# Ordering of TensorE transposes against ScalarE reads of the shared transpose bank in pass A of the two-pass fused kernel

A Trainium2 kernel in raw Bass, reviewed for correctness before it was run.

## The reference

~~~python
import numpy as np
import jax
import jax.numpy as jnp
def _softmax(x, axis=-1):
    return jax.nn.softmax(x, axis=axis)
def _gelu(x):
    return jax.nn.gelu(x, approximate=True)
def _silu(x):
    return jax.nn.silu(x)
def _sigmoid(x):
    return jax.nn.sigmoid(x)
def _layernorm(x, axis=-1, eps=1e-05):
    m = jnp.mean(x, axis=axis, keepdims=True)
    v = jnp.var(x, axis=axis, keepdims=True)
    return (x - m) / jnp.sqrt(v + eps)
def _scatter_add(tgt, idx, src, axis=0):
    return tgt.at[idx].add(src)
def _segment_sum(src, seg, n):
    return jax.ops.segment_sum(src, seg, n)
kernel_name = 'mk_flamingo_gated_d2_seqx_r4_d2bd43'
def setup_inputs(seed: int=0):
    np.random.seed(seed)
    _w = jnp.asarray
    def _rec_inputs():
        import jax
        import jax.numpy as jnp
        _rk = jax.random.key(seed)
        x = -0.0002928 + 1 * jax.random.normal(jax.random.fold_in(_rk, 1), (128, 128, 256), jnp.float32)
        _lenS = 128 - jax.random.randint(jax.random.fold_in(_rk, 7), (128,), 0, max(1, 128 // 4) + 1, jnp.int32)
        _lenS2 = 128 - jax.random.randint(jax.random.fold_in(_rk, 8), (128,), 0, max(1, 128 // 4) + 1, jnp.int32)
        _ctx_1024P = jax.random.normal(jax.random.fold_in(_rk, 11), (128, 16, 256), jnp.float32)
        _ctx_1024c = jax.random.dirichlet(jax.random.fold_in(_rk, 511), 0.3 * jnp.ones((16,), jnp.float32), (128, 128))
        _ctx_1024t = jnp.einsum('bsk,bkd->bsd', _ctx_1024c, _ctx_1024P)
        _ctx_1024t = _ctx_1024t * jax.lax.rsqrt(jnp.mean(jnp.square(_ctx_1024t)) + 1e-12) * 0.953939
        ctx_1024 = -1.39393e-06 + 0.999914 * (_ctx_1024t + 0.3 * jax.random.normal(jax.random.fold_in(_rk, 611), (128, 128, 256), jnp.float32))
        _validS = jnp.arange(128)[None, :] < _lenS[:, None]
        _validS2 = jnp.arange(128)[None, :] < _lenS2[:, None]
        _causal = jnp.tril(jnp.ones((128, 128), dtype=bool))
        mask_BxSxS2_ik1 = jnp.where(jnp.broadcast_to(_validS2[:, None, :], (128, 128, 128)), 1, 0).astype(jnp.int32)
        _g = jax.random.normal(jax.random.fold_in(_rk, 9001), (2, 2), jnp.float32)
        _g = jnp.sign(_g) * jnp.maximum(jnp.abs(_g), 1.0) + (_g == 0) * 1.0
        g_xattn = _g[0]
        g_ffn = _g[1]
        return (x, ctx_1024, mask_BxSxS2_ik1, g_xattn, g_ffn)
    x, ctx_1024, mask_BxSxS2_ik1, g_xattn, g_ffn = _rec_inputs()
    def _L0_xattn_setup():
        import jax, jax.numpy as jnp
        import numpy as np
        HEADS = 16
        key = jax.random.key(seed)
        k1, k2, k3 = jax.random.split(key, 3)
        B, S, D = (2, 512, 256)
        return {'query': jax.random.normal(k1, (B, S, D), dtype=jnp.float32), 'key': jax.random.normal(k2, (B, S, D), dtype=jnp.float32), 'value': jax.random.normal(k3, (B, S, D), dtype=jnp.float32)}
    _L0_xattn_all = _L0_xattn_setup()
    _L0_xattn_in = {k: v for k, v in _L0_xattn_all.items() if k in ()}
    del _L0_xattn_all
    def _L0_ffn_setup():
        import jax, jax.numpy as jnp
        import numpy as np
        FEATURES = 256
        D_IN = 256
        def fp8_gemm_optimized(x, input_scale, kernel, kernel_scale):
            s_in = input_scale[0]
            s_k = kernel_scale[0]
            x_q = (x.astype(jnp.float32) / s_in).astype(jnp.float8_e4m3fn)
            k_q = (kernel.astype(jnp.float32) / s_k).astype(jnp.float8_e4m3fn)
            y = jnp.dot(x_q.astype(jnp.float32), k_q.astype(jnp.float32), preferred_element_type=jnp.float32)
            return y * (s_in * s_k)
        key = jax.random.key(seed)
        kx, kk, kb = jax.random.split(key, 3)
        x = jax.random.normal(kx, (4, 2048, D_IN), dtype=jnp.float32)
        limit = np.sqrt(6.0 / (D_IN + FEATURES)).astype(np.float32)
        kernel = jax.random.uniform(kk, (D_IN, FEATURES), dtype=jnp.float32, minval=-limit, maxval=limit).astype(jnp.bfloat16)
        input_scale = jnp.ones((1,), dtype=jnp.float32)
        kernel_scale = jnp.ones((1,), dtype=jnp.float32)
        bias = jnp.zeros((FEATURES,), dtype=jnp.bfloat16)
        return {'x': x, 'kernel': kernel, 'input_scale': input_scale, 'kernel_scale': kernel_scale, 'bias': bias}
    _L0_ffn_all = _L0_ffn_setup()
    _L0_ffn_in = {k: v for k, v in _L0_ffn_all.items() if k in ('kernel', 'input_scale', 'kernel_scale', 'bias')}
    del _L0_ffn_all
    def _L1_xattn_setup():
        import jax, jax.numpy as jnp
        import numpy as np
        INPUT_DIM = 256
        HEADS = 16
        D_K = INPUT_DIM // HEADS
        B, S = (4, 512)
        key = jax.random.key(seed)
        ks = jax.random.split(key, 12)
        scale = 1.0 / np.sqrt(INPUT_DIM)
        inp = {'q': jax.random.normal(ks[0], (B, S, INPUT_DIM), jnp.float32), 'k': jax.random.normal(ks[1], (B, S, INPUT_DIM), jnp.float32), 'v': jax.random.normal(ks[2], (B, S, INPUT_DIM), jnp.float32), 'mask': jax.random.randint(ks[3], (B, S, S), 0, 2, jnp.int32), 'Wq': jax.random.normal(ks[4], (INPUT_DIM, INPUT_DIM), jnp.float32) * scale, 'bq': jnp.zeros((INPUT_DIM,), jnp.float32), 'Wk': jax.random.normal(ks[5], (INPUT_DIM, INPUT_DIM), jnp.float32) * scale, 'bk': jnp.zeros((INPUT_DIM,), jnp.float32), 'Wv': jax.random.normal(ks[6], (INPUT_DIM, INPUT_DIM), jnp.float32) * scale, 'bv': jnp.zeros((INPUT_DIM,), jnp.float32), 'Wo': jax.random.normal(ks[7], (INPUT_DIM, INPUT_DIM), jnp.float32) * scale, 'bo': jnp.zeros((INPUT_DIM,), jnp.float32)}
        return inp
    _L1_xattn_all = _L1_xattn_setup()
    _L1_xattn_in = {k: v for k, v in _L1_xattn_all.items() if k in ('Wq', 'bq', 'Wk', 'bk', 'Wv', 'bv', 'Wo', 'bo')}
    del _L1_xattn_all
    def _L1_ffn_setup():
        import jax, jax.numpy as jnp
        import numpy as np
        EPS = 1e-05
        THRESHOLD = 0.7
        QMAX = 127.0
        def _fake_quant_act(x):
            scale = jnp.maximum(jnp.max(jnp.abs(x)), 1e-08) / QMAX
            q = jnp.round(jnp.clip(x / scale, -QMAX, QMAX)) * scale
            return x + jax.lax.stop_gradient(q - x)
        def _ternary_quant_weight(w):
            absw = jnp.abs(w)
            delta = THRESHOLD * jnp.mean(absw)
            mask = (absw > delta).astype(w.dtype)
            alpha = jnp.sum(absw * mask) / jnp.maximum(jnp.sum(mask), 1.0)
            wq = alpha * jnp.sign(w) * mask
            return w + jax.lax.stop_gradient(wq - w)
        key = jax.random.key(seed)
        k1, k2 = jax.random.split(key)
        B, S, D_IN, D_OUT = (4, 2048, 256, 256)
        x = jax.random.normal(k1, (B, S, D_IN), dtype=jnp.float32)
        weight = jax.random.normal(k2, (D_OUT, D_IN), dtype=jnp.float32) * np.sqrt(2.0 / D_IN)
        gamma = jnp.ones((D_IN,), dtype=jnp.float32)
        beta = jnp.zeros((D_IN,), dtype=jnp.float32)
        return {'x': x, 'weight': weight, 'gamma': gamma, 'beta': beta}
    _L1_ffn_all = _L1_ffn_setup()
    _L1_ffn_in = {k: v for k, v in _L1_ffn_all.items() if k in ('weight', 'gamma', 'beta')}
    del _L1_ffn_all
    return {'x': x, 'ctx_1024': ctx_1024, 'mask_BxSxS2_ik1': mask_BxSxS2_ik1, 'g_xattn': g_xattn, 'g_ffn': g_ffn, 'L0_ffn_kernel': _L0_ffn_in['kernel'], 'L0_ffn_input_scale': _L0_ffn_in['input_scale'], 'L0_ffn_kernel_scale': _L0_ffn_in['kernel_scale'], 'L0_ffn_bias': _L0_ffn_in['bias'], 'L1_xattn_Wq': _L1_xattn_in['Wq'], 'L1_xattn_bq': _L1_xattn_in['bq'], 'L1_xattn_Wk': _L1_xattn_in['Wk'], 'L1_xattn_bk': _L1_xattn_in['bk'], 'L1_xattn_Wv': _L1_xattn_in['Wv'], 'L1_xattn_bv': _L1_xattn_in['bv'], 'L1_xattn_Wo': _L1_xattn_in['Wo'], 'L1_xattn_bo': _L1_xattn_in['bo'], 'L1_ffn_weight': _L1_ffn_in['weight'], 'L1_ffn_gamma': _L1_ffn_in['gamma'], 'L1_ffn_beta': _L1_ffn_in['beta']}
def reference(x, ctx_1024, mask_BxSxS2_ik1, g_xattn, g_ffn, L0_ffn_kernel, L0_ffn_input_scale, L0_ffn_kernel_scale, L0_ffn_bias, L1_xattn_Wq, L1_xattn_bq, L1_xattn_Wk, L1_xattn_bk, L1_xattn_Wv, L1_xattn_bv, L1_xattn_Wo, L1_xattn_bo, L1_ffn_weight, L1_ffn_gamma, L1_ffn_beta):
    import jax
    import jax.numpy as jnp
    def _L0_xattn_ref(query, key, value):
        import jax, jax.numpy as jnp
        import numpy as np
        HEADS = 16
        B, S, D = query.shape
        H = HEADS
        dh = D // H
        q = query.reshape(B, S, H, dh)
        k = key.reshape(B, S, H, dh)
        v = value.reshape(B, S, H, dh)
        scale = 1.0 / jnp.sqrt(jnp.asarray(dh, dtype=query.dtype))
        scores = jnp.einsum('bqhd,bkhd->bhqk', q, k) * scale
        probs = jax.nn.softmax(scores, axis=-1)
        out = jnp.einsum('bhqk,bkhd->bqhd', probs, v)
        return out.reshape(B, S, D)
    def _L0_ffn_ref(x, kernel, input_scale, kernel_scale, bias):
        import jax, jax.numpy as jnp
        import numpy as np
        FEATURES = 256
        D_IN = 256
        def fp8_gemm_optimized(x, input_scale, kernel, kernel_scale):
            s_in = input_scale[0]
            s_k = kernel_scale[0]
            x_q = (x.astype(jnp.float32) / s_in).astype(jnp.float8_e4m3fn)
            k_q = (kernel.astype(jnp.float32) / s_k).astype(jnp.float8_e4m3fn)
            y = jnp.dot(x_q.astype(jnp.float32), k_q.astype(jnp.float32), preferred_element_type=jnp.float32)
            return y * (s_in * s_k)
        dtype = jnp.bfloat16
        x = x.astype(dtype)
        orig_shape = x.shape
        x2 = x.reshape(-1, x.shape[-1])
        y = fp8_gemm_optimized(x2, input_scale, kernel, kernel_scale)
        y = y.astype(dtype) + bias
        return y.reshape(orig_shape[:-1] + (FEATURES,))
    def _L1_xattn_ref(q, k, v, mask, Wq, bq, Wk, bk, Wv, bv, Wo, bo):
        import jax, jax.numpy as jnp
        import numpy as np
        INPUT_DIM = 256
        HEADS = 16
        D_K = INPUT_DIM // HEADS
        B, S = (4, 512)
        bs = q.shape[0]
        def proj(x, W, b):
            return (x @ W.T + b).reshape(bs, -1, HEADS, D_K).transpose(0, 2, 1, 3)
        qh, kh, vh = (proj(q, Wq, bq), proj(k, Wk, bk), proj(v, Wv, bv))
        scores = jnp.einsum('bhqd,bhkd->bhqk', qh, kh) / jnp.sqrt(jnp.float32(D_K))
        scores = jnp.where(mask[:, None] == 0, jnp.float32(-1000000000.0), scores)
        attn = jax.nn.softmax(scores, axis=-1)
        ctx = jnp.einsum('bhqk,bhkd->bhqd', attn, vh)
        concat = ctx.transpose(0, 2, 1, 3).reshape(bs, -1, INPUT_DIM)
        return concat @ Wo.T + bo
    def _L1_ffn_ref(x, weight, gamma, beta):
        import jax, jax.numpy as jnp
        import numpy as np
        EPS = 1e-05
        THRESHOLD = 0.7
        QMAX = 127.0
        def _fake_quant_act(x):
            scale = jnp.maximum(jnp.max(jnp.abs(x)), 1e-08) / QMAX
            q = jnp.round(jnp.clip(x / scale, -QMAX, QMAX)) * scale
            return x + jax.lax.stop_gradient(q - x)
        def _ternary_quant_weight(w):
            absw = jnp.abs(w)
            delta = THRESHOLD * jnp.mean(absw)
            mask = (absw > delta).astype(w.dtype)
            alpha = jnp.sum(absw * mask) / jnp.maximum(jnp.sum(mask), 1.0)
            wq = alpha * jnp.sign(w) * mask
            return w + jax.lax.stop_gradient(wq - w)
        mu = jnp.mean(x, axis=-1, keepdims=True)
        var = jnp.mean(jnp.square(x - mu), axis=-1, keepdims=True)
        xn = (x - mu) * jax.lax.rsqrt(var + EPS) * gamma + beta
        xq = _fake_quant_act(xn)
        wq = _ternary_quant_weight(weight)
        return jnp.einsum('bsi,oi->bso', xq, wq)
    x = x + jnp.tanh(g_xattn[0]) * _L0_xattn_ref(_layernorm(x, axis=-1), ctx_1024, ctx_1024)
    x = x + jnp.tanh(g_ffn[0]) * _L0_ffn_ref(_layernorm(x, axis=-1), L0_ffn_kernel, L0_ffn_input_scale, L0_ffn_kernel_scale, L0_ffn_bias)
    x = x + jnp.tanh(g_xattn[1]) * _L1_xattn_ref(_layernorm(x, axis=-1), ctx_1024, ctx_1024, mask_BxSxS2_ik1, L1_xattn_Wq, L1_xattn_bq, L1_xattn_Wk, L1_xattn_bk, L1_xattn_Wv, L1_xattn_bv, L1_xattn_Wo, L1_xattn_bo)
    x = x + jnp.tanh(g_ffn[1]) * _L1_ffn_ref(_layernorm(x, axis=-1), L1_ffn_weight, L1_ffn_gamma, L1_ffn_beta)
    return x
_drawn_inputs = setup_inputs
def setup_inputs(seed=0):
    import zlib
    import numpy as np
    out = dict(_drawn_inputs(seed))
    spreads = {'g_ffn': (-1.0, 0.2),
     'L0_ffn_bias': (0.0, 0.1),
     'L1_xattn_bq': (0.0, 0.515),
     'L1_xattn_bk': (0.0, 0.8),
     'L1_xattn_bv': (0.0, 0.1),
     'L1_xattn_bo': (0.0, 0.1),
     'L1_ffn_gamma': (1.0, 0.2),
     'L1_ffn_beta': (0.0, 0.1)}
    factors = {}
    for name, (base, spread) in spreads.items():
        noise = np.random.default_rng([zlib.crc32(name.encode()), seed]).standard_normal(out[name].shape)
        drawn = base * np.exp(spread * noise) if base else spread * noise
        out[name] = jnp.asarray(drawn.astype(out[name].dtype))
    for name, factor in factors.items():
        out[name] = (out[name] * factor).astype(out[name].dtype)
    return out
~~~

## The kernel before

This version failed with a data race:

~~~text
PsumBankConflict: PSUM bank conflict (core 0): PE WRITE(bank_t1) and the earlier Activation READ(bank_t1) both use PSUM bank 5, partitions 0-31, and nothing orders them: the earlier instruction is Activation instruction #60 and engine PE is only synchronized with Activation instructions through #59. Two engines may not access one 2048-byte PSUM bank within the same 32-partition quadrant at the same time, reads included and whether or not their bytes overlap (here partitions 0-127 on Activation and 0-127 on PE): the bank is one single-ported RAM per partition and the hardware does not arbitrate. On trn2 the NEFF runs to completion and NRT reports TRAINIUM_NC_ERROR_TYPE_PSUM_COLLISION (NRT_EXEC_COMPLETED_WITH_ERR, code 1004), a colliding read can return corrupted data and a colliding Activation or DVE write is mostly dropped; measured for every pairing of a PE write, an Activation read or write and a DVE read or write in one block, clean across quadrants and across banks. Order the two with a semaphore wait, or put them on different banks. (neuron-cc's scheduler fences such pairs, in a pass concourse does not run; Tile serializes the accesses to each PSUM bank.)
Prior Instruction I-5791 : ACT Activation wait:S[a_fq_Td]>=1 out=[dt.bfloat16@ff_qT2_set:[[512, 128], [1, 512]]] in=[dt.bfloat16@bank_t1_set+512:[[1024, 128], [1, 512]], 0, 747690747629015200000000000000000000, 0] func=ActivationFunctionType.Copy  update:S[a_fq_out]++1
[cut]
~~~

Parts that the change does not touch are left out, as marked.

~~~python
from contextlib import ExitStack
import concourse.bass as bass
from concourse import mybir
FP32 = mybir.dt.float32
BF16 = mybir.dt.bfloat16
I32 = mybir.dt.int32
U32 = mybir.dt.uint32
ALU = mybir.AluOpType
ACT = mybir.ActivationFunctionType
AX = mybir.AxisListType
P = 128
D = 256
H = 16
DH = D // H
G = 4
HG = H // G
DC = D // P
VW = DH + 1
RING = 4
UNROLL = 2 * RING
EPS = 1e-5
SCALE = float(DH) ** -0.5
MASKED = -float(2 ** 100)
ROUND = 1.5 * 2.0 ** 23
# ... lines 25 to 29 left out
EXPONENT = 0x7F800000
QMAX = 127.0
THRESHOLD = 0.7
def build(nc, x, ctx, mask, g_xattn, g_ffn, f8_kernel, in_scale, kernel_scale, f8_bias,
          wq, bq, wk, bk, wv, bv, wo, bo, w_tern, gamma, beta, out):
    NB = x.shape[0]
# ... lines 36 to 42 left out
    with stack:
        def sb(name, shape, dt):
            return stack.enter_context(nc.sbuf_tensor(name, shape, dt))
        def ps(name, shape, dt):
            return stack.enter_context(nc.psum_tensor(name, shape, dt))
        def sem(name):
            return stack.enter_context(nc.semaphore(name))
        X = sb("X", [P, NB * D], FP32)
# ... lines 51 to 70 left out
        U = [sb(f"U{n}", [P, 4, P], FP32)[:, :, :] for n in range(RING)]
        UM = [sb(f"UM{n}", [P, 4, 2, P], FP32)[:, :, :, :] for n in range(RING)]
# ... lines 73 to 80 left out
        V = [sb(f"V{n}", [P, H, VW], FP32) for n in range(RING)]
# ... lines 82 to 135 left out
        CONSTS = 19
# ... lines 137 to 180 left out
        a_fq_Td = sem("a_fq_Td")
        a_fq_out = sem("a_fq_out")
        a_fy_made = sem("a_fy_made")
        a_y_out = sem("a_y_out")
# ... lines 185 to 229 left out
        A_LO, A_HI = -7, NB + 9
        A_ALONE = NB - 1
        AB = A_ALONE + 7
        B_ALONE = A_HI - AB
        B_LO, B_HI = -7, NB + 8
# ... lines 235 to 439 left out
        def _(act):
# ... lines 441 to 457 left out
            def step_a(i, k, live):
                odd = k % 2 == 1
                if odd and live(2):
                    normed(a_xn[1], i + 2, (k // 2 + 1) % 2, 3).then_inc(a_xn_made, 1)
                if not odd and live(-5):
                    normed(ff_xy[:, 1, :], i - 5, (k + 7) // 2 % 2, 1).then_inc(a_fx_made, 1)
                if live(-2):
# ... lines 465 to 489 left out
                if odd and live(-5):
                    if live(-7):
                        act.wait_ge(a_ff_scaled, (i - 7) // 2 + 1)
                    normed(ff_xy[:, 0, :], i - 5, k // 2 % 2, 0)
                if not odd and live(2):
                    normed(a_xn[0], i + 2, (k // 2 + 1) % 2, 2).then_inc(a_xn_made, 1)
                if not odd and live(-8):
                    act.wait_ge(a_fq_Td, (i - 8) // 2 + 1)
                    nc.scalar.activation(ff_qT2[:, :, :].rearrange("p c t -> p (c t)"), bank_tb[1][:, 4 * P:8 * P],
                                         ACT.Copy, scale=F8_UP).then_inc(a_fq_out, 1)
            def exp_seed(ring):
                return nc.scalar.activation(exp_pair[:, :, :, :].rearrange("p i h t -> p (i h) t"),
                                            mask_T[ring].rearrange("p (o t) -> p o t", o=1).broadcast_to([P, H // 2, P]),
                                            ACT.Copy)
            def step_b(i, k, live):
                odd = k % 2 == 1
                if live(5) and not live(4):
                    act.wait_ge(b_primed, 1)
                if live(-2):
# ... lines 509 to 514 left out
                if live(-2):
                    act.wait_ge(b_probs_made, 2 * (i - 2) + 1)
                    exp_seed(k % 2).then_inc(b_exp_seeded, 1)
                if not odd and live(4):
                    act.wait_ge(b_n1_made, (i + 4) // 2 + 1)
                    for n in range(2):
# ... lines 521 to 570 left out
        def _(vec):
# ... lines 572 to 673 left out
            def step_a(i, k, live):
# ... lines 675 to 680 left out
                if live(5):
                    vec.wait_ge(*x_landed(i + 5))
                    n_bn = a_stat_of(v.bn_stats(st6[:, :], xs(i + 5)))
                if odd and (live(5) or live(-3)) and (live(1) or live(-7)) and not live(0):
                    vec.wait_ge(a_stats_got, (i + 1) // 2 + 1)
                if live(5):
                    vec.wait_ge(a_stats, n_bn)
                    a_stat_of(v.bn_aggr(a_stat[:, s, 2 + n, :], st6[:, :]))
                if odd and live(-7):
                    vec.wait_ge(a_fx_made, (i - 7) // 2 + 1)
                    v.tensor_scalar(a_t, ff_xy[:, :, :].rearrange("p b n -> p (b n)"), scales[:, 2:3],
                                    None, ALU.mult).then_inc(a_ff_scaled, 1)
                if not odd and live(-8):
                    if live(-10) and not live(0):
                        vec.wait_ge(a_fq_Td, (i - 10) // 2 + 1)
                    vec.wait_ge(a_grid_added, (i - 8) // 2 + 1)
# ... lines 697 to 706 left out
                if odd and live(-7):
                    vec.wait_ge(a_ff_scaled, (i - 7) // 2 + 1)
                    n_e = mine(v.tensor_scalar(a_e.bitcast(U32), a_t.bitcast(U32), EXPONENT, None, ALU.bitwise_and))
                if not odd and live(-10):
                    vec.wait_ge(a_y_out, (i - 10) // 2 + 1)
                    n_y = mine(v.tensor_tensor(y, y, f8_bias_bc[:, :].rearrange("p (b n) -> p b n", b=1)
                                               .broadcast_to([P, 2, D]), ALU.add))
                if live(-3):
                    vec.wait_ge(a_x_added, i - 2)
                    n_bn = a_stat_of(v.bn_stats(st6f[:, :], xs(i - 3)))
                if odd and live(-7):
                    settle(n_e)
                    v.tensor_scalar(a_e, a_e, F8_LEAST, F8_ROUND, ALU.max, ALU.mult).then_inc(a_grid_made, 1)
                if not odd and live(-10):
                    settle(n_y)
                    v.scalar_tensor_tensor(xs2(i - 10), y.rearrange("p b n -> p (b n)"), gate[:, 2:3],
                                           xs2(i - 10), ALU.mult, ALU.add).then_inc(a_y_used, 1)
                if live(-3):
                    vec.wait_ge(a_stats, n_bn)
                    a_stat_of(v.bn_aggr(a_stat[:, s, n, :], st6f[:, :]))
            def max_seed(ring):
                return v.tensor_copy(max_pair[:, :, :, :].rearrange("p i h t -> p (i h) t"),
                                     mask_b[ring].rearrange("p (o t) -> p o t", o=1).broadcast_to([P, H // 2, P]))
            def step_b(i, k, live):
                odd = k % 2 == 1
                s, n = (k + 1) // 2 % 2, (k + 1) % 2
                if live(5) and not live(4):
                    vec.wait_ge(b_primed, 1)
                if live(-4):
                    vec.wait_ge(b_y_made, i - 3)
                    v.scalar_tensor_tensor(xs(i - 4), bank_m[:, D:2 * D], gate[:, 1:2], xs(i - 4),
                                           ALU.mult, ALU.add).then_inc(b_y_added, 1)
                if live(-5):
                    vec.wait_ge(b_y_added, i - 4)
                    n_f = b_stat_of(v.bn_stats(st6_b[n][:, 6:12], xs(i - 5)))
                if live(7):
                    n_bn = b_stat_of(v.bn_stats(st6_b[n][:, 0:6], xs(i + 7)))
                if live(0):
                    vec.wait_ge(b_max_scores, 2 * i + 1)
                    n_max = mine(max_of(0, k % 2))
                    settle(n_max)
                    max_seed(k % RING).then_inc(b_max_seeded, 1)
                if live(-3):
                    vec.wait_ge(b_attn_back, i - 2)
                    mine(v.reciprocal(rden[:, :], bank_oh[:, :, DH]))
                    settle()
                    attn_scaled().then_inc(b_attn_normed, 1)
                if live(1):
                    vec.wait_ge(*mask_landed(i + 1))
                    v.tensor_scalar(mask_b[(k + 1) % RING], mask_i[(k + 1) % 2], 0.0, MASKED,
                                    ALU.is_equal, ALU.mult).then_inc(b_mask_made, 1)
                def biased(pair, part):
                    return v.tensor_tensor(pair.rearrange("p c b t -> p c (b t)"),
                                           bank_t[0][:, :].rearrange("p (c n) -> p c n", c=DC),
                                           bqk_T[:, part * DC:(part + 1) * DC].rearrange("p (c o) -> p c o", o=1)
                                           .broadcast_to([P, DC, 2 * P]), ALU.add)
                if odd and live(1) or not odd and live(2):
                    vec.wait_ge(b_qk_proj, i + 3)
                    (biased(k_pair[(k + 1) // 2 % RING], 1) if odd else biased(q_pair[(k + 2) // 2 % 2], 0))\
                        .then_inc(b_qk_made, 1)
                if odd and (live(7) or live(-5)) and (live(3) or live(-9)) and not live(0):
                    vec.wait_ge(b_stats_got, (i + 3) // 2 + 1)
                if live(-5):
                    vec.wait_ge(b_stats, n_f)
                    b_stat_of(v.bn_aggr(a_stat[:, s, n, :], st6_b[n][:, 6:12]))
                if live(7):
                    vec.wait_ge(b_stats, n_bn)
                    b_stat_of(v.bn_aggr(a_stat[:, s, 2 + n, :], st6_b[n][:, 0:6]))
                if live(-8):
                    vec.wait_ge(b_n2_scaled, i - 7)
                    v.tensor_reduce(col(absmax, i - 8), n2[(k + 1) % 2], axis=AX.X, op=ALU.max,
                                    apply_absolute_value=True).then_inc(b_n2_used, 1)
                if live(0):
                    vec.wait_ge(b_max_scores, 2 * i + 2)
                    max_of(1, k % 2).then_inc(b_max_made, 1)
                if live(1):
                    vec.wait_ge(b_mask_made, i + 2)
                    if live(0):
                        vec.wait_ge(b_max_made, i + 1)
                    max_seed((k + 1) % RING).then_inc(b_max_seeded, 1)
            both_passes(step_a, step_b, edge)
            vec.wait_ge(b_n2_used, NB)
            v.tensor_reduce(nmax[:, 0:1], absmax[:, :], axis=AX.X, op=ALU.max).then_inc(scale_in, 1)
            vec.wait_ge(scale_all, 1)
            mine(v.tensor_scalar(nmax[:, 2:3], nmax[:, 1:2], 1e-8, 1.0 / QMAX, ALU.max, ALU.mult))
            settle()
            mine(v.reciprocal(nmax[:, 3:4], nmax[:, 2:3]))
            mine(v.tensor_tensor(nmax[:, 4:5], nmax[:, 2:3], alpha[:, :], ALU.mult))
            settle()
            mine(v.tensor_scalar(rstd4[:, :], rstd4[:, :], nmax[:, 3:4], None, ALU.mult))
            mine(v.tensor_scalar(shift4[:, :], shift4[:, :], nmax[:, 3:4], None, ALU.mult))
            mine(v.tensor_scalar(gb_T[:, 1, :], gb_T[:, 1, :], nmax[:, 3:4], None, ALU.mult))
            settle()
            vec.drain().then_inc(pass_end, 1)
            vec.wait_ge(pass_end, 5)
            def step_c(i, k, live):
                if live(0):
                    vec.wait_ge(c_out, i + 1)
                    v.tensor_scalar(c_qT[k].rearrange("p c b t -> p (c b t)"), c_f[k].rearrange("p c b t -> p (c b t)"),
                                    ROUND, ROUND, ALU.add, ALU.subtract).then_inc(c_q_made, 1)
                if live(-1):
                    vec.wait_ge(c_y_made, i)
                    v.scalar_tensor_tensor(xs2(2 * i - 2), bank_y[(k + 3) % RING],
                                           nmax[:, 4:5], xs2(2 * i - 2), ALU.mult, ALU.add).then_inc(c_x_done, 1)
                if live(3):
                    v.tensor_scalar(c_x[(k + 3) % RING][:, D:2 * D], xs(2 * i + 7), col(rstd4, 2 * i + 7),
                                    col(shift4, 2 * i + 7), ALU.mult, ALU.add).then_inc(c_normed_v, 1)
            steps_c(step_c, -3, NB // 2 + 1)
        @block.tensor
        def _(pe):
            pe.wait_ge(ident_made, 2)
            pe.wait_ge(weights_in, 16 * 5)
            mm = nc.tensor.matmul
            def weight_T(n):
                w = X[:, (NB - 10 + 2 * n) * D:(NB - 8 + 2 * n) * D]
                for ic in range(DC):
                    for oc in range(DC):
                        last = nc.tensor.transpose(
                            bank_t[n % 2][:, (ic * DC + oc) * P:(ic * DC + oc + 1) * P],
                            w[:, oc * D + ic * P:oc * D + (ic + 1) * P], identf[:, :])
                last.then_inc(set_w_T, 1)
            for n in range(4):
                if n >= 2:
                    pe.wait_ge(set_w_out, n - 1)
                weight_T(n)
            pe.wait_ge(tern_sum, 1)
            mm(bank_m[:, 0:1], ones, nmax[:, 0:1], start=True, stop=True).then_inc(tern_tot, 1)
            pe.wait_ge(tern_sum, 2)
            mm(bank_m[:, 1:3], ones, nmax[:, 3:5], start=True, stop=True).then_inc(tern_tot, 1)
            pe.wait_ge(set_w_out, 4)
            weight_T(4)
            pe.wait_ge(bv_made, 1)
            for c in range(DC):
                last = mm(max_pair[:, 0, 0:2, :].rearrange("p h t -> p (h t)"), bv_cols[:, c, :], woT[:, c, :],
                          start=c == 0, stop=c == DC - 1)
            last.then_inc(bv_out, 1)
            pe.wait_ge(setup_done, 1)
            def attn_transposes():
                for g in range(G):
                    last = nc.tensor.transpose(bank_o[:, g * P:(g + 1) * P], attn_T[:, g, :], identf[:, :])
                return last
            def add_shift(n, ring, start, masked=0):
                for r in (2 * (1 - n), 2 * (1 - n) + 1):
                    if r == 3 and masked:
                        pe.wait_ge(a_masked, masked)
                    last = mm(exp_pair[:, r % 2, :, :], ones_b[32 * r:32 * r + 32, :],
                              sh_T[ring][32 * r:32 * r + 32, :], start=start, stop=False, skip_group_check=True)
                return last
            def max_mm(r, c, now, start):
                return mm(max_pair[:, r % 2, 2 * c:2 * c + 2, :], now[0][32 * r:32 * r + 32, c, :],
                          now[1][32 * r:32 * r + 32, c, :, :], start=start, stop=True, skip_group_check=True)
            def exp_mm(r, c, before):
                return mm(exp_pair[:, r % 2, 2 * c:2 * c + 2, :], before[0][32 * r:32 * r + 32, c, :],
                          before[1][32 * r:32 * r + 32, c, :, :], start=False, stop=True, skip_group_check=True)
            def weigh(k4, n, c, j):
                r, e = 2 * n + j // 2, j % 2
                return mm(bank_o[32 * j:32 * j + VW, (2 * c + n) * P:(2 * c + n + 1) * P],
                          V[k4][:, 8 * c + 2 * r + e, :], a_probs[n][:, r % 2 * HG + 2 * c + e, :],
                          start=True, stop=True)
            def fill_a(i, n, k, live):
                now = (U[k % RING][:, 0:DC], UM[k % RING][:, DC:2 * DC])
                before = (U[(k + 2) % RING][:, DC:2 * DC], UM[(k + 2) % RING][:, 0:DC])
                lo, hi = 2 * n, 2 * (1 - n)
                if live(-2):
                    if n == 1:
                        pe.wait_ge(a_probs_made, 2 * (i - 2) + 1)
                    elif live(-3):
                        pe.wait_ge(a_probs_made, 2 * (i - 3) + 2)
                    add_shift(n, k % 2, True, i + 1 if live(0) and n == 0 else 0)
                elif live(0):
                    pe.wait_ge(a_masked, i + 1)
                for c in range(DC):
                    if live(0):
                        if c == 0 and n + 2 * i > 0:
                            pe.wait_ge(a_max_made, 2 * i + n)
                        max_mm(lo, c, now, True)
                        last = max_mm(lo + 1, c, now, True)
                        if c == DC - 1:
                            last.then_inc(a_max_scores, 1)
                    if live(-2):
                        exp_mm(hi, c, before)
                        last = exp_mm(hi + 1, c, before)
                        if c == DC - 1:
                            last.then_inc(a_scores, 1)
            def step_a(i, k, live):
                odd = k % 2 == 1
                fill_a(i, 0, k, live)
                if live(-3):
                    if not live(-2):
                        pe.wait_ge(a_probs_made, 2 * (i - 3) + 2)
                    for c in range(DC):
                        for j in range(HG):
                            last = weigh((k + 1) % RING, 0, c, j)
                    last.then_inc(a_attn_made, 1)
                if live(1):
                    s = (k + 1) % RING
                    pe.wait_ge(a_xn_made, i + 2)
                    for n in range(DC):
                        nc.tensor.transpose(bank_t[0][:, n * P:(n + 1) * P], a_xn[(k + 1) % 2][:, n * P:(n + 1) * P],
                                            identf[:, :])
                    pe.wait_ge(*ctx_landed(i + 1, 0))
                    for n in range(DC):
                        last = nc.tensor.transpose(bank_t[0][:, (DC + n) * P:(DC + n + 1) * P],
                                                   a_ctx[s][:, n * P:(n + 1) * P], identf[:, :])
                    last.then_inc(a_in_Td, 1)
                if live(-1):
                    pe.wait_ge(a_shift_made, i)
                    for b in range(4):
                        last = nc.tensor.transpose(bank_tb[1][:, b * P:(b + 1) * P], sh[:, b * P:(b + 1) * P],
                                                   ident[:, :])
                    last.then_inc(a_shift_Td, 1)
                if odd and live(-9):
                    pe.wait_ge(a_fq_out, (i - 9) // 2 + 1)
                    for b in range(2):
                        for c in range(DC):
                            last = mm(bank_m[:, b * D:(b + 1) * D], ff_qT2[:, DC * b + c, :], f8_w[:, c, :],
                                      start=c == 0, stop=c == DC - 1)
                    last.then_inc(a_fy_made, 1)
                if live(-3):
                    pe.wait_ge(a_attn_out, i - 2)
                    attn_transposes().then_inc(a_attn_back, 1)
                fill_a(i, 1, k, live)
                if live(-2):
                    if live(-3):
                        pe.wait_ge(a_attn_normed, i - 2)
                    if not live(0):
                        pe.wait_ge(a_v_made, i - 1)
                if live(-1) and not live(-2):
                    pe.wait_ge(a_shift_out, i)
                if live(-2):
                    for c in range(DC):
                        for j in range(HG):
                            if live(-1) and c == 0 and j == 1:
                                pe.wait_ge(a_shift_out, i)
                            weigh((k + 2) % RING, 1, c, j)
                if not odd and live(-8):
                    pe.wait_ge(a_fq_made, (i - 8) // 2 + 1)
                    for n in range(2 * DC):
                        last = nc.tensor.transpose(bank_tb[1][:, (4 + n) * P:(5 + n) * P],
                                                   ff_qq[:, n // DC, n % DC * P:(n % DC + 1) * P], ident[:, :])
                    last.then_inc(a_fq_Td, 1)
            def fill_b(i, n, k, live):
                now = (qT[k % RING], k_eo[k % 2])
                before = (kT[(k + 6) % UNROLL], q_eo[(k + 2) % RING])
                lo, hi = 2 * n, 2 * (1 - n)
                for c in range(DC):
                    if live(0):
                        if c == 0:
                            pe.wait_ge(b_max_seeded, 2 * i + n + 1)
                        max_mm(lo, c, now, False)
                        last = max_mm(lo + 1, c, now, False)
                        if c == DC - 1:
                            last.then_inc(b_max_scores, 1)
                    if live(-2):
                        if c == 0:
                            pe.wait_ge(b_exp_seeded, 2 * (i - 2) + n + 1)
                        exp_mm(hi, c, before)
                        exp_mm(hi + 1, c, before)
                if live(-2):
                    add_shift(n, k % 2, False).then_inc(b_scores, 1)
            def step_b(i, k, live):
                odd = k % 2 == 1
                if live(5) and not live(4):
                    for b in bank_max + bank_exp:
                        last = mm(b, ident[:, :], ident[:, :].rearrange("p (o t) -> p o t", o=1)
                                  .broadcast_to([P, HG, P]), start=True, stop=True, skip_group_check=True)
                    last.then_inc(b_primed, 1)
                if live(0) and not live(-3):
                    pe.wait_ge(b_masked, i + 1)
                fill_b(i, 0, k, live)
                if live(-3):
                    pe.wait_ge(b_attn_out, i - 2)
                    attn_transposes().then_inc(b_attn_back, 1)
                if live(-1):
                    pe.wait_ge(b_shift_made, i)
                    for b in range(4):
                        if odd and live(1) and b >= 2:
                            pe.wait_ge(*ctx_landed(i + b - 1, 1))
                        nc.tensor.transpose(bank_tb[1][:, b * P:(b + 1) * P], sh[:, b * P:(b + 1) * P], ident[:, :])
                    nc.tensor.transpose(bank_tb[1][:, 4 * P:5 * P], mask_b[(k + 3) % RING], ident[:, :])\
                      .then_inc(b_shift_Td, 1)
                elif odd and live(1):
                    for b in range(2, 4):
                        pe.wait_ge(*ctx_landed(i + b - 1, 1))
                if live(3):
                    pe.wait_ge(b_in_out, i + 4)
                def project_pair(w, src):
                    for n in range(DC):
                        for c in range(DC):
                            last = mm(bank_t[0][:, n * D:(n + 1) * D].rearrange("p (b t) -> p b t", b=2),
                                      w[:, c, n * P:(n + 1) * P], src(c), start=c == 0, stop=c == DC - 1)
                    last.then_inc(b_qk_proj, 1)
                if odd and live(1):
                    project_pair(wkT, lambda c: ctx_pair[(k + 1) // 2 % 2][:, :, c, :])
                elif not odd and live(2):
                    project_pair(wqT, lambda c: xn_T[:, c, :, :])
                if live(-4):
                    pe.wait_ge(b_y_added, i - 3)
                if live(1) and not live(-2) and (k + AB) % 2 == 1:
                    pe.wait_ge(a_y_out, (i + AB - 9) // 2 + 1)
                if live(1):
                    for c in range(DC):
                        last = mm(bank_m[:, 0:D], ctx_T[(k + 1) % RING][:, c, :], wvT[:, c, :],
                                  start=c == 0, stop=c == DC - 1)
                    last.then_inc(b_v_proj, 1)
                fill_b(i, 1, k, live)
                if live(-1) and not live(-2):
                    pe.wait_ge(b_shift_out, i)
                if live(-2):
                    if live(-3):
                        pe.wait_ge(b_attn_normed, i - 2)
                    for c in range(DC):
                        for j in range(HG):
                            if live(-1) and c == 0 and j == 1:
                                pe.wait_ge(b_shift_out, i)
                            if live(4) and c == 0 and j == 2:
                                pe.wait_ge(b_xn_made, i + 5)
                            weigh((k + 2) % RING, 1, c, j)
                if live(-3):
                    if not live(-2):
                        pe.wait_ge(b_attn_normed, i - 2)
                    for c in range(DC):
                        last = nc.tensor.transpose(bank_t[1][:, D + c * P:D + (c + 1) * P], attn[:, c * P:(c + 1) * P],
                                                   identf[:, :])
                    last.then_inc(b_cn_Td, 1)
                if odd and live(1) or not odd and live(2):
                    pe.wait_ge(b_qk_made, i + 3)
                if live(4):
                    if not live(-2):
                        pe.wait_ge(b_xn_made, i + 5)
                    for c in range(DC):
                        last = nc.tensor.transpose(bank_t[0][:, c * P:(c + 1) * P], a_xn[k % 2][:, c * P:(c + 1) * P],
                                                   identf[:, :])
                    last.then_inc(b_in_Td, 1)
                if live(-2):
                    for c in range(DC):
                        for j in range(HG):
                            if c == 0 and j == 0:
                                pe.wait_ge(b_probs_made, 2 * (i - 2) + 2)
                            if live(1) and c == 0 and j == 1:
                                pe.wait_ge(b_v_out, i + 2)
                            if live(1) and c == 0 and j == 2:
                                pe.wait_ge(b_masked, i + 2)
                            last = weigh((k + 2) % RING, 0, c, j)
                    last.then_inc(b_attn_made, 1)
                elif live(1):
                    pe.wait_ge(b_v_out, i + 2)
                if live(-3):
                    pe.wait_ge(b_cn_out, i - 2)
                    for c in range(DC):
                        last = mm(bank_m[:, D:2 * D], cn_nT[:, c, :], woT[:, c, :], start=c == 0, stop=c == DC - 1)
                    last.then_inc(b_y_made, 1)
            both_passes(step_a, step_b)
            pe.drain().then_inc(pass_end, 1)
            pe.wait_ge(pass_end, 5)
            def step_c(i, k, live):
                if live(2):
                    s = (k + 2) % RING
                    pe.wait_ge(c_normed, i + 3)
                    for n in range(2 * DC):
                        if n == DC:
                            pe.wait_ge(c_normed_v, i + 3)
                        last = nc.tensor.transpose(bank_x[s][:, n * P:(n + 1) * P], c_x[s][:, n * P:(n + 1) * P],
                                                   identf[:, :])
                    last.then_inc(c_Td, 1)
                if live(0):
                    pe.wait_ge(c_q_made, i + 1)
                    y = bank_y[k % RING]
                    for n in range(2 * DC):
                        last = mm(y[:, n // DC * D:(n // DC + 1) * D], c_qT[k][:, n % DC, n // DC, :],
                                  tern[:, n % DC, :], start=n % DC == 0, stop=n % DC == DC - 1)
                    last.then_inc(c_y_made, 1)
            steps_c(step_c, -2, NB // 2)
INPUTS = ['x', 'ctx_1024', 'mask_BxSxS2_ik1', 'g_xattn', 'g_ffn', 'L0_ffn_kernel', 'L0_ffn_input_scale',
          'L0_ffn_kernel_scale', 'L0_ffn_bias', 'L1_xattn_Wq', 'L1_xattn_bq', 'L1_xattn_Wk', 'L1_xattn_bk',
          'L1_xattn_Wv', 'L1_xattn_bv', 'L1_xattn_Wo', 'L1_xattn_bo', 'L1_ffn_weight', 'L1_ffn_gamma',
          'L1_ffn_beta']
def kernel(**inputs):
    import numpy as np
    import concourse.bacc as bacc
    from concourse.bass_utils import run_bass_kernel_spmd
    nc = bacc.Bacc("TRN2", target_bir_lowering=False, num_devices=1)
    arrays, args = {}, []
    for name in INPUTS:
        a = np.ascontiguousarray(inputs[name])
        arrays[f"in_{name}"] = a
        args.append(nc.dram_tensor(f"in_{name}", a.shape, mybir.dt.from_np(a.dtype), kind="ExternalInput").ap())
    shape = arrays["in_x"].shape
    args.append(nc.dram_tensor("out_y", shape, FP32, kind="ExternalOutput").ap())
    build(nc, *args)
    r = run_bass_kernel_spmd(nc, [arrays], core_ids=[0])
    return r.results[0]["out_y"]
~~~

## The change

Pass A uses one PSUM bank, `bank_t[1]`, for two things: the softmax-shift transposes in its first half and, every second step, the quantised FFN activations in its second half, which ScalarE copies out to `ff_qT2`. The change makes TensorE wait for that copy (`a_fq_out`) before the next odd step's shift transposes write the bank again. While input transposes are still issued, the wait sits before the second context transpose. In the tail, where there are none, it sits directly before the shift transposes.

~~~diff
--- before.py
+++ after.py
@@ -905,13 +905,17 @@
                         nc.tensor.transpose(bank_t[0][:, n * P:(n + 1) * P], a_xn[(k + 1) % 2][:, n * P:(n + 1) * P],
                                             identf[:, :])
                     pe.wait_ge(*ctx_landed(i + 1, 0))
                     for n in range(DC):
+                        if n == 1 and odd and live(-9):
+                            pe.wait_ge(a_fq_out, (i - 9) // 2 + 1)
                         last = nc.tensor.transpose(bank_t[0][:, (DC + n) * P:(DC + n + 1) * P],
                                                    a_ctx[s][:, n * P:(n + 1) * P], identf[:, :])
                     last.then_inc(a_in_Td, 1)
                 if live(-1):
                     pe.wait_ge(a_shift_made, i)
+                    if odd and live(-9) and not live(1):
+                        pe.wait_ge(a_fq_out, (i - 9) // 2 + 1)
                     for b in range(4):
                         last = nc.tensor.transpose(bank_tb[1][:, b * P:(b + 1) * P], sh[:, b * P:(b + 1) * P],
                                                    ident[:, :])
                     last.then_inc(a_shift_Td, 1)
~~~

## The check

The check is the build for the chip, then a run in the instruction-level simulator with its race detector on. The run must end, and the outputs must be finite and agree with the reference within bounds. The ways it can end:

A. it passes
B. a data race: two accesses to the same memory (SBUF, PSUM or DRAM) that nothing orders, a PSUM bank conflict among them
C. a semaphore race: a wait that different increments can meet, or an increment or clear that is not ordered with a wait and can change what the wait sees
D. deadlock or hang: instructions wait on each other for ever, whether the build finds the cycle, the simulator stops, or the run times out
E. NaN or inf turns up in an output or on the way
F. wrong values: finite, but they differ from the reference by more than the check allows
G. a read of memory that was never written or still holds another tile's data, or an access out of bounds
H. the build refuses the kernel: no space, an operand or instruction that the hardware rules do not allow, or a check of the builder such as low-precision accumulation
I. the chip stops the program with an error

## The review, before the run

**The reported pair, bank 5 in pass A.** At an even step i−1, PE writes `bank_tb[1][:, 4 * P:8 * P]`, and ACT copies it out as the last instruction of its `step_a`. At odd step i, PE writes `bank_tb[1][:, b * P:(b + 1) * P]`. The Trainium skill's PSUM page says collisions go by bank and 32-partition quadrant, so disjoint columns do not help.
- The new wait is `(i - 9) // 2 + 1`. The copy at step i−1 is increment `(i - 1 - 8) // 2 + 1`, the same number. At i=9 both are 1.
- Odd steps 9 to 125 take the `live(1)` branch. With NB=128, i=127 takes the `not live(1)` branch. From i=129 no shift transposes remain, and the old wait still guards the FFN matmul.
- The other pairs in this bank are closed. `a_shift_out` is awaited before the FFN transposes, and `a_fq_Td` orders the ACT copy after them.

**Deadlock from the earlier wait.** For odd i, `pe.wait_ge(a_xn_made, i + 2)` already needs the `a_xn[0]` instruction that directly precedes the FFN copy in ACT step i−1. That copy then needs only `a_fq_Td`, sent at the end of PE step i−1. At i=127, ACT step 126 should likewise need only PE work already issued. Safe.

**Semaphore counts.** Only ACT increments `a_fq_out`, once per pair. The repeated wait is redundant and harmless.

**`ff_qT2` and `bank_m`.** ACT rewrites `ff_qT2` after an `a_fq_Td` that follows the previous FFN matmul in PE order. In the overlap, `bank_m` is guarded by `pe.wait_ge(a_y_out, (i + AB - 9) // 2 + 1)` and by `b_v_out`. Safe on the visible code.

**The A-to-B hand-over, least trusted.** The earlier run stopped near step 9, so it says nothing about this region.
- `A_ALONE = NB - 1` gives `AB = NB + 6`, so B step −5 shares a trip with A step NB+1.
- `step_a` must come first in that trip. B step 1 waits for `a_y_out` = 64, which comes from the FFN matmul of A step NB+7; the opposite order would hang.
- At A step NB+1, `live(-2)` still holds for block NB−1. `fill_a(i, 1, k, live)` writes the second half of its scores into `exp_pair` and raises `a_scores`. ACT then reads both exp banks and makes probability half 2·NB.
- After those writes, PE waits only for `a_attn_normed` ≥ NB−1 and `a_v_made` ≥ NB. The first belongs to block NB−2. The second is V of block NB−1, which by the ordering of the steady steps should be made by step NB. Neither appears to follow ACT's second exponential. The last direct ACT wait is `a_probs_made` ≥ 2·NB−1, the first half.
- PE then enters `step_b(-5)`, where `if live(5) and not live(4):` runs `for b in bank_max + bank_exp:` with no wait in front, and overwrites the exp banks.
- The missing wait, `a_probs_made` ≥ 2·NB, first appears at A step NB+2, one trip too late. ACT and DVE wait for `b_primed`, but that orders only their later work.

This looks like an unordered PE write against an ACT read on the exp banks. The hidden `both_passes` body and ACT lines could still hold an ordering. The PE stream is fully shown and has none, and PE passes no `edge`.

**Max banks in the hand-over.** The last maximum read should precede `a_shift_made` = NB, awaited at A step NB. Likely safe.

**Pass B, bank 5.** Shift and mask transposes, then `b_shift_out`, then `b_cn_Td`, then `b_cn_out`: closed, provided the mask copy is covered by `b_shift_out`.

**Shapes, dtypes, numerics.** The diff adds only waits, so values, operands and space are untouched.

Chances: A 0.35, B 0.54, C 0.02, D 0.03, E 0.01, F 0.03, G 0.01, H 0.01, I 0.00.

Forecast: B

## The result

The version failed with a data race.

~~~text
PsumBankConflict: PSUM bank conflict (core 0): Activation READ(bank_exp) and the earlier PE WRITE(bank_exp) both use PSUM bank 2, partitions 0-31, and nothing orders them: the earlier instruction is PE instruction #6647 and engine Activation is only synchronized with PE instructions through #6636. Two engines may not access one 2048-byte PSUM bank within the same 32-partition quadrant at the same time, reads included and whether or not their bytes overlap (here partitions 0-127 on PE and 0-127 on Activation): the bank is one single-ported RAM per partition and the hardware does not arbitrate. On trn2 the NEFF runs to completion and NRT reports TRAINIUM_NC_ERROR_TYPE_PSUM_COLLISION (NRT_EXEC_COMPLETED_WITH_ERR, code 1004), a colliding read can return corrupted data and a colliding Activation or DVE write is mostly dropped; measured for every pairing of a PE write, an Activation read or write and a DVE read or write in one block, clean across quadrants and across banks. Order the two with a semaphore wait, or put them on different banks. (neuron-cc's scheduler fences such pairs, in a pass concourse does not run; Tile serializes the accesses to each PSUM bank.)
Prior Instruction I-26108 :  PE Matmult out=[dt.float32@bank_exp_set:[[1024, 128], [1, 512]]] in=[dt.bfloat16@ident_set:[[128, 128], [0, 4], [1, 128]], dt.bfloat16@ident_set:[[128, 128], [1, 128]]] start_tensor_calc=True stop_tensor_calc=True tile_size=(128, 128) tile_position=(0, 0) 
Current Instruction I-7769 : ACT Activation wait:S[a_scores]>=256 out=[dt.float32@probs0_set:[[1024, 128], [1, 1024]]] in=[dt.float32@bank_exp_set:[[1024, 128], [1, 1024]], 0, 0.25, 0] func=ActivationFunctionType.Exp  update:S[a_probs_made]++1
~~~

## The repair

A later version passed the same check. Against the failing version:

~~~diff
--- before.py
+++ after.py
@@ -965,18 +965,19 @@
                         if c == 0:
                             pe.wait_ge(b_exp_seeded, 2 * (i - 2) + n + 1)
                         exp_mm(hi, c, before)
                         exp_mm(hi + 1, c, before)
                 if live(-2):
                     add_shift(n, k % 2, False).then_inc(b_scores, 1)
             def step_b(i, k, live):
                 odd = k % 2 == 1
                 if live(5) and not live(4):
+                    pe.wait_ge(a_probs_made, 2 * NB)
                     for b in bank_max + bank_exp:
                         last = mm(b, ident[:, :], ident[:, :].rearrange("p (o t) -> p o t", o=1)
                                   .broadcast_to([P, HG, P]), start=True, stop=True, skip_group_check=True)
                     last.then_inc(b_primed, 1)
                 if live(0) and not live(-3):
                     pe.wait_ge(b_masked, i + 1)
                 fill_b(i, 0, k, live)
                 if live(-3):
                     pe.wait_ge(b_attn_out, i - 2)
~~~

## Why

**The fault.** The change's waits on `a_fq_out` deal with bank 5, and this run no longer reports that bank. It stops much later, at the hand-over from pass A to pass B, on `bank_exp` in bank 2. The lines at fault stand in the TensorE `step_b`, which the change does not touch:

`if live(5) and not live(4):` followed directly by `for b in bank_max + bank_exp:`

This priming loop overwrites both max banks and both exp banks with identity products. No wait in front of it says that ScalarE has finished with pass A's last scores.

**Which trip.** With NB = 128, `A_ALONE = NB - 1` is 127 and `AB = A_ALONE + 7` is 134. The guard holds at B step −5, which shares its trip with A step −5 + 134 = 129. There `live(-2)` still holds, for block 127.

**Order on TensorE at A step 129.**
1. `fill_a(i, 1, k, live)` waits for `a_probs_made` ≥ 2·127 + 1 = 255.
2. It writes the last half of the scores into `exp_pair` and raises `a_scores`. Two increments per block make this the 256th.
3. It waits for `a_attn_normed` ≥ 127 and `a_v_made` ≥ 128, then issues DC·HG = 8 `weigh` matmuls.
4. The step is odd, so the FFN transposes are skipped.
5. `step_b` primes: two max banks, then the first exp bank.

ScalarE's read is the printed one: it waits for `S[a_scores]>=256`, reads 1024 columns of `bank_exp` and raises `a_probs_made`. Step 3 does not wait for it.

**The tool's numbers agree.** If #6636 is the matmul that raised `a_scores` to 256 and waits take no number, the 8 `weigh` matmuls are #6637 to #6644. The two max-bank writes are #6645 and #6646, and the first exp-bank write is #6647, the number reported. The printed matmul has `ident` on both sides and 512 output columns, which is the priming instruction.

ScalarE's wait orders its read after #6636. Nothing orders #6647 after the read. In the run the PE write came first, so the exponential could take identity values in place of the second half of block 127's scores.

The wait that would have covered this exists one trip too late. Under `if live(-3):` and `if not live(-2):`, A step 130 waits for `a_probs_made` ≥ 2·127 + 2 = 256.

**The repair.** Its one added line, `pe.wait_ge(a_probs_made, 2 * NB)`, asks for that same 256 before priming. The printed activation makes the 256th increment on completion, so both exp banks have been read before either is overwritten. This cures the fault, because it orders the overwrite after the read rather than moving it to a quieter moment.

It added no deadlock: the activation's printed wait is `a_scores` ≥ 256, which PE raises earlier in its own order, though the ACT lines before it are left out. The later version ran to the end and passed. It keeps the change's `a_fq_out` waits.

**Not settled.** The tool names only the first exp bank; the second is in the same 1024-column read. The wait also precedes the max-bank writes, which no run reports. Placing it between the max and exp writes might suffice; not run. The wrong values themselves were not seen, because the run stopped at the conflict.

## On a chip

Yes, it could do harm. The tool message and the Trainium skill's PSUM page both say that a TensorE write and a ScalarE read on one bank and quadrant at once raise a collision error and can return wrong data. By the code alone, a write that lands first also replaces the second half of block 127's scores, so those probabilities would be wrong; whether the two would meet in time on a chip is not shown.

## The review in hindsight

The forecast was right, and so was the cause. The deciding step was counting TensorE's waits at A step NB+1 and finding that they reach only "`a_probs_made` ≥ 2·NB−1, the first half", while the loop `for b in bank_max + bank_exp:` follows "with no wait in front". It also placed the missing wait, "`a_probs_made` ≥ 2·NB", as appearing "one trip too late". The repair adds exactly that wait in front of the loop.

The review closed the bank 5 suspicions, and nothing in either later run contradicts that. It also saw that the earlier run, stopped near step 9, said nothing about the hand-over.

Its reserve about the left-out `both_passes` body and ACT lines was fair: who raises `a_v_made` and `a_attn_normed`, and after what, is not printed. The message, in which the priming write comes before the read with nothing ordering them, now shows that neither wait covers the read.

## What to carry to other kernels

When one pass hands PSUM banks to the next, take the first instruction of the new pass that touches each bank and find the wait in that engine's own stream that covers each other engine's last access in the old pass. Work out the semaphore value for the last trip: here 255 was awaited and 256 was needed. A run that stops at an early conflict gives no evidence about later trips, so after mending one bank check the prologue and the tail by hand. A wait that a steady step gets from its successor can be missing where other code comes in ahead of that successor.
